# Layer norm, causal attention and a two-of-eight expert mixture with shared expert

A Trainium2 kernel in raw Bass, and a series of changes to it. Each change is traced through the code, then its result is given.

A setup block loads weights, builds constants and computes the layer-norm statistics of all sixteen batches. The attention block then runs one sixteen-step schedule per engine over a prologue, sixteen batches and a tail. The tensor engine computes score rows for maxima, score columns for the exponential, the value products and the transposes and projections listed in `PIECES`, which pass through the one PSUM tensor `ps_m`. Counting semaphores such as `rows_ready`, `exp_done` and the per-kind `ready` and `taken` order the engines and the DMAs issued by SP. Later stages route each token to two of eight experts, scatter the rows into slots, run the experts and combine them with a shared expert.

## The inputs

The reference program's inputs, by name, type and shape:

~~~text
L0_attn_x: float32 [16, 512, 256]
L0_attn_Wq: float32 [256, 256]
L0_attn_bq: float32 [256]
L0_attn_Wk: float32 [256, 256]
L0_attn_bk: float32 [256]
L0_attn_Wv: float32 [256, 256]
L0_attn_bv: float32 [256]
L0_attn_Wo: float32 [256, 256]
L0_attn_bo: float32 [256]
L0_attn_J_attn: float32 [16, 16, 16]
L0_attn_lambda_attn: float32 []
L0_ffn_ln_scale: float32 [256]
L0_ffn_ln_bias: float32 [256]
L0_ffn_gate_w: float32 [8, 256]
L0_ffn_Wg: float32 [8, 256, 512]
L0_ffn_Wu: float32 [8, 256, 512]
L0_ffn_Wd: float32 [8, 512, 256]
L0_ffn_sWg: float32 [256, 512]
L0_ffn_sWu: float32 [256, 512]
L0_ffn_sWd: float32 [512, 256]
~~~

## The kernel

This version passes the check below. Parts that the changes do not touch are left out, as marked.

~~~python
import concourse.bass as bass
from concourse import mybir
from contextlib import ExitStack
F32 = mybir.dt.float32
F32R = mybir.dt.float32r
BF16 = mybir.dt.bfloat16
I32 = mybir.dt.int32
ALU = mybir.AluOpType
ACT = mybir.ActivationFunctionType
AX = mybir.AxisListType
P = 128
NB, S, D = 16, 512, 256
H, HD = 16, 16
KT = D // P
TT = S // P
NT = NB * TT
HG = 4
G = H // HG
PG = P // HD
NE, INTER = 8, 512
IT = INTER // P
EPS = 1e-5
MASK = -1e30
NSLOT = 2 * NT + NE - 1
ZR = 3
LEAD = 7
STEPS = G * TT
STACK = 3 * 2 * HD
MROW = STACK
LOADS = 16 * 12
PROLOGUE, TAIL = -1, NB
SHARED_FIRST = 9
class Batch:
    def __init__(self, i, off):
        self.i, self.off = i, off
        self.v = off if isinstance(i, int) and i == 0 else i * 2 + off
        self.par = off % 2
        self.fixed = isinstance(i, int)
    def plus(self, k):
        return Batch(self.i, self.off + k)
    def half(self):
        return self.off // 2 if self.fixed else self.i + self.off // 2
    def at_least(self, n):
        return (not self.fixed) or self.off >= n
    def at_most(self, n):
        return (not self.fixed) or self.off <= n
def over_batches(eng, batch):
    batch(Batch(0, PROLOGUE))
    batch(Batch(0, 0))
    with eng.Fori(0, NB // 2 - 2) as i:
        batch(Batch(i, 1))
        batch(Batch(i, 2))
    for last in (NB - 3, NB - 2, NB - 1, TAIL):
        batch(Batch(0, last))
PIECES = [
    (0, 0, "xt", 0, 1), (0, 1, "xt", 1, 1),
    (1, 0, "ot", 3, -1), (1, 1, "mt", 1, 0),
    (2, 0, "k", 0, 1), (2, 1, "k", 1, 1),
    (3, 0, "q", 0, 1), (3, 1, "q", 1, 1),
    (4, 0, "qj", 0, 1), (4, 1, "qj", 1, 1),
    (5, 0, "ot", 0, 0), (5, 1, "mt", 2, 0),
    (6, 1, "v", 0, 1),
    (7, 1, "v", 1, 1),
    (8, 0, "ont", 0, -1),
    (9, 0, "ot", 1, 0), (9, 1, "mt", 3, 0),
    (10, 0, "ont", 1, -1),
    (11, 0, "out", 0, -1),
    (12, 0, "out", 1, -1),
    (13, 0, "ot", 2, 0), (13, 1, "mt", 0, 1),
    (14, 0, "gt", 0, -1), (14, 1, "gt", 1, -1),
    (15, 1, "lg", 0, -1),
]
PER_BATCH = {"xt": 2, "k": 2, "q": 2, "qj": 2, "v": 2, "mt": G, "ot": G, "ont": 2, "out": 2, "gt": 2, "lg": 1}
# ... lines 74 to 92 left out
def build(nc, x, wqT, bq, wkT, bk, wvT, bv, woT, bo, J, lam, lns, lnb, gwT, Wg, Wu, Wd, sWg, sWu, sWd, out):
    x_v = x.rearrange("b (t p) d -> b p t d", p=P)
    k_parts = nc.dram_tensor("k_parts", [2, 2, 2, H, HD, S], F32, kind="Internal").ap()
    q_parts = nc.dram_tensor("q_parts", [2, 2, 2, H, HD, S], F32, kind="Internal").ap()
    x1_d = nc.dram_tensor("x1_d", [NB, P, TT, D], F32, kind="Internal").ap()
    ys_d = nc.dram_tensor("ys_d", [NT, P, D], F32, kind="Internal").ap()
    xs_d = nc.dram_tensor("xs_d", [NSLOT * P, D], F32, kind="Internal").ap()
    yo_d = nc.dram_tensor("yo_d", [NSLOT * P, D], F32, kind="Internal").ap()
    top = ExitStack()
    with top:
        def sbt(ctx, name, shape, dt=F32):
            return ctx.enter_context(nc.sbuf_tensor(name, shape, dt))
# ... lines 105 to 111 left out
        xs_zeroed = top.enter_context(nc.semaphore("xs_zeroed"))
# ... lines 113 to 119 left out
def attention_stage(nc, ctx, sbt, x_v, wqT, bq, wkT, bk, wvT, bv, woT, bo, J, lam,
                    k_parts, q_parts, x1_d, xs_d, ident, ones, mv2, eps, xs_zeroed,
                    lns, lnb, gwT, gws, gwb, logits):
    def sb(name, shape, dt=F32):
        return sbt(ctx, name, shape, dt)
    def sem(name):
        return ctx.enter_context(nc.semaphore(name))
# ... lines 127 to 137 left out
    mask_bf = sb("mask_bf", [P, P], BF16)
    mv1 = sb("mv1", [P, NT, 2])
    rstd1 = sb("rstd1", [P, NT])
    st1 = sb("st1", [P, 2, TT, 6])
    zrows = sb("zrows", [P, ZR * D])
    pace_v = sb("pace_v", [1, 1])
    with nc.cleanup_on_exit(), ExitStack() as c1:
        mvt = sbt(c1, "mvt", [P, 2, TT, 2])
        gw = sbt(c1, "gw", [P, KT, NE])
        sc = sbt(c1, "ln_sc", [P, KT])
        bi = sbt(c1, "ln_bi", [P, KT])
        xs1 = sbt(c1, "xs1", [P, 4, TT, D])
        s_w = nc.alloc_semaphore("s_w")
        s_j = nc.alloc_semaphore("s_j")
        s_x = [nc.alloc_semaphore(f"s_x{r}") for r in range(4)]
        s_jz = nc.alloc_semaphore("s_jz")
        s_id0 = nc.alloc_semaphore("s_id0")
        s_id = nc.alloc_semaphore("s_id")
        s_st = nc.alloc_semaphore("s_st")
        s_ag = nc.alloc_semaphore("s_ag")
        s_cp = nc.alloc_semaphore("s_cp")
        s_ep = nc.alloc_semaphore("s_ep")
        s_sq = nc.alloc_semaphore("s_sq")
        block = c1.enter_context(nc.Block())
        @block.sync
        def _(sp):
            for r in range(4):
                sp.dma_start(xs1[:, r], x_v[r]).then_inc(s_x[r], 16)
            with sp.Fori(1, NB // 4) as i:
                for r in range(4):
                    sp.wait_ge(s_st, (i - 1) * 16 + 4 * r + 4)
                    sp.nop(nofuse=True)
                    sp.dma_start(xs1[:, r], x_v[bass.ds(i * 4 + r, 1)].rearrange("o p t d -> (o p) t d")).then_inc(s_x[r], 16)
            sp.wait_ge(s_w, 16 * 16)
            sp.nop(nofuse=True)
            sp.wait_ge(s_j, 16 * H)
            sp.nop(nofuse=True)
        @block.scalar
        def _(act):
            for t, src in ((wq, wqT), (wk, wkT), (wv, wvT), (wo, woT)):
                act.dma_start(t[:], src.rearrange("(k p) n -> p k n", p=P)).then_inc(s_w, 16)
            for g in range(2):
                for t, src in ((bq_c, bq), (bk_c, bk)):
                    act.dma_start(t[:, g:g + 1], src[g * P:(g + 1) * P].rearrange("(p o) -> p o", o=1)).then_inc(s_w, 16)
            act.dma_start(bv_b[:], bv.rearrange("(o n) -> o n", o=1).to_broadcast([P, D])).then_inc(s_w, 16)
            act.dma_start(bo_b[:], bo.rearrange("(o n) -> o n", o=1).to_broadcast([P, D])).then_inc(s_w, 16)
            act.dma_start(lam_b[:], lam.rearrange("(o n) -> o n", o=1).to_broadcast([P, 1])).then_inc(s_w, 16)
            act.dma_start(gw[:], gwT.rearrange("(k p) n -> p k n", p=P)).then_inc(s_w, 16)
            for k in range(KT):
                for t, src in ((sc, lns), (bi, lnb)):
                    act.dma_start(t[:, k:k + 1], src[k * P:(k + 1) * P].rearrange("(p o) -> p o", o=1)).then_inc(s_w, 16)
            act.wait_ge(s_jz, 1)
            for h in range(H):
                r = (h % PG) * HD
                act.dma_start(jb[r:r + HD, h // PG, r:r + HD], J[h]).then_inc(s_j, 16)
            act.wait_ge(s_ep, 1)
            act.wait_ge(s_cp, NB)
            nc.scalar.activation(rstd1[:], mv1[:, :, 1], ACT.Sqrt, bias=eps[:, 0:1]).then_inc(s_sq, 1)
        @block.gpsimd
        def _(pool):
            nc.gpsimd.memset(jb[:], 0.0).then_inc(s_jz, 1)
            nc.gpsimd.memset(zrows[:], 0.0)
            nc.gpsimd.memset(ident[:], 0.0).then_inc(s_id0, 1)
            nc.gpsimd.memset(ident_bf[:], 0.0).then_inc(s_id0, 1)
            nc.gpsimd.memset(mask_bf[:], 0.0).then_inc(s_id0, 1)
            nc.gpsimd.memset(ones[:], 1.0).then_inc(s_id0, 1)
            pool.wait_ge(s_id0, 4)
            for t in (ident, ident_bf):
                nc.gpsimd.affine_select(out=t[:], in_=t[:], compare_op=ALU.not_equal, fill=1.0, base=0,
                                        pattern=[[-1, P]], channel_multiplier=1).then_inc(s_id, 1)
            nc.gpsimd.affine_select(out=mask_bf[:], in_=mask_bf[:], compare_op=ALU.is_ge, fill=MASK, base=0,
                                    pattern=[[-1, P]], channel_multiplier=1).then_inc(s_id, 1)
            pool.wait_ge(s_w, 16 * 16)
            for k in range(KT):
                nc.gpsimd.tensor_scalar(gws[:, k], gw[:, k], sc[:, k:k + 1], None, ALU.mult)
                nc.gpsimd.tensor_scalar(gwb[:, k], gw[:, k], bi[:, k:k + 1], None, ALU.mult)
            pool.wait_ge(s_j, 16 * H)
            nc.gpsimd.tensor_scalar(jb[:], jb[:], lam_b[:, 0:1], None, ALU.mult).then_inc(s_id, 1)
        @block.vector
        def _(dve):
            nc.vector.memset(eps[:], EPS).then_inc(s_ep, 1)
            def stats(i, r, first):
                dve.wait_ge(s_x[r], i * 16 + 16 if not first else 16)
                for t in range(TT):
                    if not (first and r < 2):
                        dve.wait_ge(s_ag, (i * 16 if not first else 0) + 4 * r - 4)
                    nc.vector.bn_stats(st1[:, r % 2, t], xs1[:, r, t]).then_inc(s_st, 1)
                dve.wait_ge(s_st, (i * 16 if not first else 0) + 4 * r + TT)
                nc.vector.tensor_copy(pace_v[:], eps[0:1])
                for t in range(TT):
                    a = nc.vector.bn_aggr(mvt[:, r % 2, t], st1[:, r % 2, t])
                a.then_inc(s_ag, 4)
                dve.wait_ge(s_ag, (i * 16 if not first else 0) + 4 * r + TT)
                nc.vector.tensor_copy(mv1[:, 4 * r:4 * r + TT] if first else mv1[:, bass.ds(i * 16 + 4 * r, TT)], mvt[:, r % 2])\
                    .then_inc(s_cp, 1)
            for r in range(4):
                stats(0, r, True)
            with dve.Fori(1, NB // 4) as i:
                for r in range(4):
                    stats(i, r, False)
            dve.wait_ge(s_sq, 1)
            nc.vector.reciprocal(rstd1[:], rstd1[:])
    qs = sb("qs", [P, 6 * HG, S], F32R)
    ks = sb("ks", [P, 6 * HG, S], F32R)
    xn = sb("xn", [P, TT, D])
    xT = sb("xT", [P, KT, S])
    lin = sb("lin", [P, 2, S])
    th = sb("th", [P, 2, S])
    part = {n: sb("part_" + n, [P, 2, S], F32R) for n in ("kh", "kl", "th", "tl")}
    vt = sb("vt", [P, 2, TT, H, 2 * HD])
    probs = sb("probs", [P, 2, HG, S])
    mx = sb("mx", [P, 2, TT, HG])
    nm = sb("nm", [P, TT, P], F32R)
    mT = sb("mT", [P, S], F32R)
    osb = sb("osb", [P, S])
    rec = sb("rec", [P, TT, HG])
    on = sb("on", [P, 2, TT, D])
    onT = sb("onT", [P, KT, S])
# ... lines 256 to 259 left out
    ps_rows = [ctx.enter_context(nc.psum_tensor(f"ps_rows{r}", [P, S], F32)) for r in range(2)]
    ps_cols = [ctx.enter_context(nc.psum_tensor(f"ps_cols{r}", [P, 2, S], F32)) for r in range(2)]
    ps_o = ctx.enter_context(nc.psum_tensor("ps_o", [P, S], F32))
    ps_m = ctx.enter_context(nc.psum_tensor("ps_m", [P, S], F32))
# ... lines 264 to 287 left out
    stack23 = [sem(f"stack23_{r}") for r in range(2)]
    rec_ready = sem("rec_ready")
    x1_stored = [sem(f"x1_stored{r}") for r in range(2)]
    st2_ready = sem("st2_ready")
    mvs_ready = sem("mvs_ready")
    const_ready = sem("const_ready")
    def count(kind, j, b):
        return b.v * PER_BATCH[kind] + j + 1
    def unit(b, n):
        m = n + LEAD
        return b.plus(m // STEPS), (m % STEPS) // TT, m % TT
    block = ctx.enter_context(nc.Block())
    @block.tensor
    def _(pe):
        def piece(b, n, place):
            for kind, j, d, before in pieces_at(b, n, place):
# ... lines 304 to 331 left out
                elif kind == "ont":
                    pe.wait_ge(taken["ot"], count("ot", G - 1, d))
                    for t in range(TT):
                        mm = nc.tensor.transpose(ps_m[:, t * P:(t + 1) * P], on[:, d.par, t, j * P:(j + 1) * P], ident[:])
# ... lines 336 to 353 left out
        def rows(b, n, h):
            d, g, it = unit(b, n)
            if not (d.at_least(0) and d.at_most(NB - 1)):
                return
            first = d.fixed and d.off == 0 and g == 0 and it == 0 and h < 2
            if g != 1 and it == 0 and h == 0:
                if g == 0:
                    pe.wait_ge(stack01[d.par], (d.half() + 1) * LOADS)
                else:
                    pe.wait_ge(stack23[g - 2], (d.v + 1) * LOADS)
            if not first:
                pe.wait_ge(max_done, d.v * (STEPS * HG) + (g * TT + it) * HG + h - 1)
            hh = slot(d, g) + h
            bank = ps_rows[h % 2]
            nc.tensor.matmul(bank[:, 0:(it + 1) * P], qs[0:STACK, hh, it * P:(it + 1) * P],
                             ks[0:STACK, hh, 0:(it + 1) * P], start=True, stop=False)
            nc.tensor.matmul(bank[:, it * P:(it + 1) * P], ident_bf[:], mask_bf[:], start=False, stop=True)\
                .then_inc(rows_ready, 1)
        def cols(b, n, pair):
            g, jt = n // TT, n % TT
            if pair == 0 and jt == 0:
                pe.wait_ge(mrow_loaded, (b.v * G + g + 1) * 16 * HG)
            if not (b.fixed and b.off == 0 and n == 0):
                pe.wait_ge(exp_done, (b.v * STEPS + n) * 2 + pair - 1)
            for e in range(2):
                hh = slot(b, g) + 2 * pair + e
                mm = nc.tensor.matmul(ps_cols[pair][:, e, jt * P:S], ks[0:MROW + 2, hh, jt * P:(jt + 1) * P],
                                      qs[0:MROW + 2, hh, jt * P:S], start=True, stop=True)
            mm.then_inc(cols_ready, 1)
        def pv(b, n):
            g, jt = n // TT, n % TT
            pe.wait_ge(sel_done, b.v * STEPS + n + 1)
            if n == 0:
                pe.wait_ge(taken["v"], count("v", 1, b))
            if jt == 0 and not (b.fixed and b.off == 0 and g == 0):
                pe.wait_ge(o_taken, b.v * G + g)
            for h in range(HG):
                mm = nc.tensor.matmul(ps_o[2 * HD * h:2 * HD * (h + 1), jt * P:S], vt[:, b.par, jt, g * HG + h],
                                      probs[:, n % 2, h, jt * P:S], start=jt == 0, stop=jt == TT - 1)
            mm.then_inc(pv_done, 1)
        def batch(b):
            att = b.at_least(0) and b.at_most(NB - 1)
            for n in range(STEPS):
                rows(b, n, 0)
                if att:
                    cols(b, n, 0)
                rows(b, n, 1)
                piece(b, n, 0)
                rows(b, n, 2)
                if att:
                    cols(b, n, 1)
                rows(b, n, 3)
                if n > 0 and att:
                    pv(b, n - 1)
                if n == 0 and b.at_least(1):
                    pv(b.plus(-1), STEPS - 1)
                piece(b, n, 1)
        pe.wait_ge(const_ready, 3)
        over_batches(pe, batch)
    @block.scalar
    def _(act):
        def piece(b, n, place):
            for kind, j, d, _ in pieces_at(b, n, place):
                if kind == "xt":
                    act.wait_ge(ready[kind], count(kind, j, d))
                    nc.scalar.activation(xT[:, j], ps_m[:], ACT.Copy).then_inc(taken[kind], 1)
                elif kind in ("k", "q"):
                    c = 0 if kind == "k" else 2
                    act.wait_ge(taken[kind], count(kind, j, d))
                    if kind == "k":
                        if d.at_least(1):
                            act.wait_ge(ready["qj"], d.v * 2 + j - 1)
                    else:
                        act.wait_ge(tlo_done, d.v * 2 + 1 + j)
# ... lines 428 to 441 left out
                elif kind == "mt":
                    act.wait_ge(ready[kind], count(kind, j, d))
                    if j > 0 or d.at_least(1):
                        act.wait_ge(mrow_loaded, (d.v * G + j) * 16 * HG)
                    nc.scalar.activation(mT[0:2 * HG], ps_m[0:2 * HG], ACT.Copy).then_inc(taken[kind], 1)
                elif kind in ("ont", "gt"):
                    act.wait_ge(ready[kind], count(kind, j, d))
                    nc.scalar.activation(onT[:, j], ps_m[:], ACT.Copy).then_inc(taken[kind], 1)
        def exps(b, n, pair):
            g, jt = n // TT, n % TT
            act.wait_ge(cols_ready, (b.v * STEPS + n) * 2 + pair + 1)
            if pair == 0 and not (b.fixed and b.off == 0 and n < 2):
                act.wait_ge(pv_done, b.v * STEPS + n - 1)
            nc.scalar.activation(probs[:, n % 2, 2 * pair:2 * pair + 2, jt * P:S], ps_cols[pair][:, :, jt * P:S],
                                 ACT.Exp).then_inc(exp_done, 1)
        def o_copy(b, g):
            act.wait_ge(pv_done, b.v * STEPS + (g + 1) * TT)
            if g > 0 or b.at_least(1):
                act.wait_ge(ready["ot"], b.v * G + g)
            nc.scalar.activation(osb[:], ps_o[:], ACT.Copy).then_inc(o_taken, 1)
        def batch(b):
            att = b.at_least(0) and b.at_most(NB - 1)
            for n in range(STEPS):
                if att:
                    exps(b, n, 0)
                piece(b, n, 0)
                if att:
                    exps(b, n, 1)
                if n % TT == 0:
                    if n > 0 and att:
                        o_copy(b, n // TT - 1)
                    if n == 0 and b.at_least(1):
                        o_copy(b.plus(-1), G - 1)
                piece(b, n, 1)
        over_batches(act, batch)
    @block.vector
    def _(dve):
        def layer_norm(d):
            dve.wait_ge(x_loaded, (d.v + 1) * 16)
            for t in range(TT):
                if d.fixed:
                    m, r = mv1[:, d.off * TT + t, 0:1], rstd1[:, d.off * TT + t:d.off * TT + t + 1]
                else:
                    m = mv1[:, bass.ds(d.v * TT + t, 1), 0]
# ... lines 486 to 488 left out
        def maximum(b, n, h):
# ... lines 490 to 492 left out
            gb = g % 2
            dve.wait_ge(rows_ready, d.v * (STEPS * HG) + (g * TT + it) * HG + h + 1)
            nc.vector.tensor_reduce(mx[:, gb, it, h:h + 1], ps_rows[h % 2][:, 0:(it + 1) * P], AX.X, ALU.max)\
                .then_inc(max_done, 1)
            if it == TT - 1 and h == HG - 1:
                dve.wait_ge(max_done, d.v * (STEPS * HG) + (g + 1) * TT * HG)
                if g > 0 or d.at_least(1):
                    dve.wait_ge(ready["mt"], d.v * G + g)
                pair = nm[:, :, 0:2 * HG].rearrange("p t (h two) -> p t h two", two=2)
                nc.vector.tensor_scalar(pair[:, :, :, 0], mx[:, gb], -1.0, None, ALU.mult).then_inc(nmh_ready, 1)
# ... lines 503 to 506 left out
        def piece(b, n, place):
            for kind, j, d, _ in pieces_at(b, n, place):
# ... lines 509 to 531 left out
                elif kind == "ot":
                    pso = ps_m[:].rearrange("p (t h e) -> p t h e", t=TT, h=HG)
                    nc.vector.reciprocal(rec[:], pso[:, :, :, HD]).then_inc(rec_ready, 1)
                    dve.wait_ge(rec_ready, d.v * G + j + 1)
                    nc.vector.tensor_tensor(
# ... lines 537 to 548 left out
        def statistics(d, t):
            if t == 0 or t == 2:
                dve.wait_ge(taken["out"], count("out", t // 2, d))
            nc.vector.bn_stats(st2[:, t], xres[:, t]).then_inc(st2_ready, 1)
            if t == TT - 1:
                dve.wait_ge(st2_ready, (d.v + 1) * TT)
                nc.vector.tensor_copy(pace_v[:], eps[0:1])
                for k in range(TT):
                    s_ = nc.vector.bn_aggr(mvs[:, k], st2[:, k])
                s_.then_inc(mvs_ready, 1)
                dve.wait_ge(mvs_ready, d.v + 1)
                at = d.v * TT
                nc.vector.tensor_copy(mv2[:, at:at + TT] if d.fixed else mv2[:, bass.ds(at, TT)], mvs[:])
        def batch(b):
            for n in range(STEPS):
                maximum(b, n, 0)
                maximum(b, n, 1)
                piece(b, n, 0)
                maximum(b, n, 2)
                maximum(b, n, 3)
                piece(b, n, 1)
                if 11 <= n < 11 + TT and piece_exists(b, -1):
                    statistics(b.plus(-1), n - 11)
                if n == 9 and b.plus(2).at_most(NB - 1):
                    layer_norm(b.plus(2))
        layer_norm(Batch(0, 0))
        nc.vector.memset(nm[:].bitcast(F32), 0.0).then_inc(const_ready, 1)
        nc.vector.memset(vt[:, :, :, :, HD:2 * HD], 1.0).then_inc(const_ready, 1)
        over_batches(dve, batch)
    @block.gpsimd
    def _(pool):
        def piece(b, n, place):
            for kind, j, d, _ in pieces_at(b, n, place):
                if kind in ("k", "q"):
                    c = 0 if kind == "k" else 2
                    pool.wait_ge(hi_done, d.v * 4 + c + j + 1)
                    if kind == "q" or d.at_least(1):
                        pool.wait_ge(lin_out[j], (d.v * 2 + c // 2) * 32)
                    nc.gpsimd.tensor_tensor(part["kl"][:, j], lin[:, j], part["kh"][:, j].bitcast(F32), ALU.subtract)\
                        .then_inc(lo_done, 1)
                    if kind == "k":
                        pool.wait_ge(thi_done, d.v * 4 + j + 1)
                        if d.at_least(1):
                            pool.wait_ge(tan_out[j], d.v * 64)
                        nc.gpsimd.tensor_tensor(part["tl"][:, j], th[:, j], part["th"][:, j].bitcast(F32), ALU.subtract)\
                            .then_inc(tlo_done, 1)
        def select(b, n):
            jt = n % TT
            pool.wait_ge(exp_done, (b.v * STEPS + n) * 2 + 2)
            nc.gpsimd.tensor_tensor(pace[:, n % 2:n % 2 + 1], eps[0:1], eps[0:1], ALU.add)
            blk = probs[:, n % 2, :, jt * P:(jt + 1) * P]
            nc.gpsimd.affine_select(out=blk, in_=blk, compare_op=ALU.is_ge, fill=0.0, base=0,
                                    pattern=[[0, HG], [1, P]], channel_multiplier=-1).then_inc(sel_done, 1)
        def batch(b):
            att = b.at_least(0) and b.at_most(NB - 1)
            for n in range(STEPS):
                piece(b, n, 0)
                if att:
                    select(b, n)
                piece(b, n, 1)
                if n == 6 and piece_exists(b, -1):
                    d = b.plus(-1)
                    pool.wait_ge(xres_loaded, (d.v + 1) * 16)
                    nc.gpsimd.tensor_tensor(xres[:], xres[:], bo_b[:].unsqueeze(1).to_broadcast([P, TT, D]), ALU.add)\
                        .then_inc(xres_ready, 1)
        nc.gpsimd.memset(ks[MROW:P].bitcast(F32), 1.0).then_inc(const_ready, 1)
        over_batches(pool, batch)
    @block.sync
    def _(sp):
        assert NSLOT == (NB - 1) * ZR * ZR
        xs_z = xs_d.rearrange("(a p s) d -> a p (s d)", p=P, s=ZR)
        def store(d, kind, j, row, done, tile, out_sem):
            dram = k_parts if kind == "k" else q_parts
            sp.wait_ge(*done)
            sp.nop(nofuse=True)
            sp.dma_start(dram[d.par, row[0], row[1], j * PG:(j + 1) * PG].rearrange("h r t -> (h r) t"), part[tile][:, j].bitcast(F32))\
                .then_inc(out_sem[j], 16)
        def store_parts(d, kind, j):
            if kind == "k" and j == 0 and d.at_least(2):
                sp.wait_ge(stack23[1], (d.v - 1) * LOADS)
                sp.nop(nofuse=True)
            if kind in ("k", "q"):
                n = d.v * 4 + (0 if kind == "k" else 2) + j + 1
# ... lines 632 to 645 left out
        KEY_PARTS, QUERY_PARTS = (0, 1, 0), (0, 0, 1)
# ... lines 647 to 656 left out
        def load_queries01(d, side):
            for j in range(2):
                sp.wait_ge((lin_out, tan_out)[side][j], (d.v + 1) * 64)
                sp.nop(nofuse=True)
            load_stack(d, 0, 2, qs, q_parts, QUERY_PARTS, stack01[d.par], (side,))
        def load_group(d, g):
            if d.at_least(1):
                sp.wait_ge(cols_ready, ((d.v - 1) * STEPS + (g + 1) * TT) * 2)
                sp.nop(nofuse=True)
            load_stack(d, g, 1, ks, k_parts, KEY_PARTS, stack23[g - 2])
            load_stack(d, g, 1, qs, q_parts, QUERY_PARTS, stack23[g - 2])
        def max_rows(d, g):
            sp.wait_ge(taken["mt"], d.v * G + g + 1)
            sp.nop(nofuse=True)
            for h in range(HG):
                sp.dma_start(qs[MROW:MROW + 2, slot(d, g) + h].bitcast(F32), mT[2 * h:2 * h + 2, :].bitcast(F32)).then_inc(mrow_loaded, 16)
        def x_of(view, d):
            return view[d.off] if d.fixed else view[bass.ds(d.v, 1)].rearrange("o p t e -> (o p) t e")
        def batch(b):
            for n in range(STEPS):
                if n == 3 and b.plus(2).at_most(NB - 1):
                    sp.wait_ge(ready["xt"], (b.v + 2) * 2)
                    sp.nop(nofuse=True)
                    sp.dma_start(xn[:], x_of(x_v, b.plus(2))).then_inc(x_loaded, 16)
                if n == 0 and b.at_least(0) and b.at_most(NB - 1):
                    load_group(b, 3)
                for place in range(2):
                    for kind, j, d, _ in pieces_at(b, n, place):
                        if kind in ("k", "q", "qj"):
                            store_parts(d, kind, j)
                            if (kind, j) == ("q", 1):
                                load_keys01(d)
                            if (kind, j) == ("qj", 1):
                                load_queries01(d, 0)
                                load_queries01(d, 1)
                        elif kind == "mt":
                            max_rows(d, j)
                        elif kind == "out":
                            sp.wait_ge(taken["out"], count("out", j, d))
                            sp.nop(nofuse=True)
                            sp.dma_start(x_of(x1_d, d)[:, 2 * j:2 * j + 2], xres[:, 2 * j:2 * j + 2]).then_inc(x1_stored[j], 16)
                if n == 12 and b.plus(1).at_most(NB - 1):
                    load_group(b.plus(1), 2)
                if n in (9, 10, 11) and b.at_least(0) and b.at_most(NB - 2):
                    at = b.v * ZR + n - 9
                    dest = xs_z[at] if b.fixed else xs_z[bass.ds(at, 1)].rearrange("o p n -> (o p) n")
                    sp.dma_start(dest, zrows[:]).then_inc(xs_zeroed, 16)
                if n == 15 and b.at_least(0) and b.at_most(NB - 1):
                    if b.at_least(1):
                        sp.wait_ge(x1_stored[0], b.v * 16)
                        sp.nop(nofuse=True)
                        sp.wait_ge(x1_stored[1], b.v * 16)
                        sp.nop(nofuse=True)
                        sp.wait_ge(st2_ready, b.v * TT)
                        sp.nop(nofuse=True)
                        sp.wait_ge(ready["gt"], b.v * 2)
                        sp.nop(nofuse=True)
                    sp.dma_start(xres[:], x_of(x_v, b)).then_inc(xres_loaded, 16)
        sp.dma_start(xn[:], x_of(x_v, Batch(0, 0))).then_inc(x_loaded, 16)
        over_batches(sp, batch)
        for j in range(2):
            sp.wait_ge(x1_stored[j], NB * 16)
        sp.wait_ge(xs_zeroed, NSLOT // ZR * 16)
def moe_stages(nc, ctx, sbt, gws, gwb, logits, Wg, Wu, Wd, sWg, sWu, sWd, out,
               x1_d, ys_d, xs_d, yo_d, ident, ones, mv2, eps):
    pos = sbt(ctx, "pos", [P, NT, 2], I32)
    wgt = [sbt(ctx, f"wgt{r}", [P, NT]) for r in range(2)]
    slot_e = sbt(ctx, "slot_e", [1, NSLOT], I32)
    rstd2 = sbt(ctx, "rstd2", [P, NT])
    shared_weights = (sWg, sWu, sWd)
    with ExitStack() as c:
        xall = sbt(c, "xall", [P, NT, D])
        with nc.cleanup_on_exit(), ExitStack() as c1:
            route_stage(nc, c1, sbt, x1_d, xall, ones, mv2, eps, rstd2, logits, gws, gwb, pos, wgt, slot_e)
        with ExitStack() as c1:
            scatter_stage(nc, c1, sbt, shared_weights, x1_d, xall, ys_d, xs_d, ident, mv2, rstd2, pos)
    with ExitStack() as c:
        expert_stage(nc, c, sbt, Wg, Wu, Wd, xs_d, yo_d, ident, slot_e)
    with ExitStack() as c:
        combine_stage(nc, c, sbt, shared_weights, x1_d, yo_d, ys_d, out, ident, mv2, rstd2, pos, wgt)
PART_PAIRS = ((0, 0), (0, 1), (1, 0))
class SharedExpert:
    def __init__(self, nc, ctx, sbt, tag, base, count, weights, x1_d, ys_d, ident, mv2, rstd2):
        def sb(name, shape, dt=F32):
            return sbt(ctx, name + tag, shape, dt)
        def sem(name):
            return ctx.enter_context(nc.semaphore(name + tag))
# ... lines 744 to 757 left out
        self.ps_t = [ctx.enter_context(nc.psum_tensor(f"ps_t{r}" + tag, [P, S], F32)) for r in range(2)]
        self.ps_g = [ctx.enter_context(nc.psum_tensor(f"ps_g{r}" + tag, [P, S], F32)) for r in range(2)]
        self.ps_u = [ctx.enter_context(nc.psum_tensor(f"ps_u{r}" + tag, [P, S], F32)) for r in range(2)]
        self.ps_y = [ctx.enter_context(nc.psum_tensor(f"ps_y{r}" + tag, [P, 2, D], F32)) for r in range(2)]
# ... lines 762 to 829 left out
    def gate_up(self, pe, s, i):
# ... lines 831 to 833 left out
        for w, bank, freed, done in ((self.wg, self.ps_g, self.sg_ready, self.g_ready),
# ... lines 835 to 841 left out
            mm.then_inc(done, 1)
    def down(self, pe, s):
        nc = self.nc
        pe.wait_ge(self.h_lo, s.v * IT + IT)
        for j in range(2):
            if s.at_least(1):
                pe.wait_ge(self.y_taken, s.v * 2 + j - 1)
            for tt in range(2):
                t = 2 * j + tt
                for at, (hp, wp) in enumerate(PART_PAIRS):
                    for i in range(IT):
                        mm = nc.tensor.matmul(self.ps_y[j][:, tt], self.hT[:, s.par, hp, i, t * P:(t + 1) * P], self.wd[:, wp, i],
                                              start=at == 0 and i == 0, stop=at == 2 and i == IT - 1)
            mm.then_inc(self.y_ready, 1)
# ... lines 856 to 952 left out
def route_stage(nc, ctx, sbt, x1_d, xall, ones, mv2, eps, rstd2, logits, gws, gwb, pos, wgt, slot_e):
    def sb(name, shape, dt=F32):
        return sbt(ctx, name, shape, dt)
    def sem(name):
        return nc.alloc_semaphore(name)
# ... lines 958 to 978 left out
    ps_s = ctx.enter_context(nc.psum_tensor("ps_s", [P, 2, NE], F32))
    ps_r = ctx.enter_context(nc.psum_tensor("ps_r", [P, NT, NE], F32))
    ps_n = ctx.enter_context(nc.psum_tensor("ps_n", [P, NT, NE], F32))
# ... lines 982 to 996 left out
    def _(pe):
        for c, w in enumerate((gws, gwb)):
            for k in range(KT):
                mm = nc.tensor.matmul(ps_s[:, c], ones[:], w[:, k], start=k == 0, stop=k == KT - 1)
        mm.then_inc(sums_ready, 1)
        pe.wait_ge(chosen, 1)
        pe.wait_ge(lower_ready, 1)
        nc.tensor.matmul(ps_r[:].rearrange("p t e -> p (t e)"), lower[:], rank[:].rearrange("p t e -> p (t e)"), start=True, stop=True)
        nc.tensor.matmul(ps_n[:].rearrange("p t e -> p (t e)"), ones[:], rank[:].rearrange("p t e -> p (t e)"), start=True, stop=True)\
            .then_inc(ranked, 1)
    @block.scalar
    def _(act):
        nc.scalar.activation(rstd2[:], mv2[:, :, 1], ACT.Sqrt, bias=eps[:, 0:1]).then_inc(root, 1)
        act.wait_ge(v3_ready, 1)
        nc.scalar.activation(rr[:], v3[:], ACT.Sqrt, bias=eps[:, 0:1]).then_inc(root, 1)
        act.wait_ge(exp_in, 1)
        nc.scalar.activation(prob[:], a[:], ACT.Exp).then_inc(exp_out, 1)
    @block.gpsimd
    def _(pool):
        nc.gpsimd.memset(lower[:], 1.0).then_inc(filled, 1)
        pool.wait_ge(filled, 1)
        nc.gpsimd.affine_select(out=lower[:], in_=lower[:], compare_op=ALU.is_gt, fill=0.0, base=0,
                                pattern=[[1, P]], channel_multiplier=-1).then_inc(lower_ready, 1)
        nc.gpsimd.iota(desc[:], pattern=[[-1, NE]], base=NE, channel_multiplier=0,
                       allow_small_or_imprecise_dtypes=True).then_inc(iotas, 1)
        nc.gpsimd.iota(start[:], pattern=[[P, NSLOT]], base=0, channel_multiplier=0,
                       allow_small_or_imprecise_dtypes=True).then_inc(iotas, 1)
    @block.sync
    def _(sp):
        x1_v = x1_d.rearrange("b p t d -> p b t d")
        n = NB // 4
        for c in range(4):
            sp.dma_start(xall[:, c * n * TT:(c + 1) * n * TT].rearrange("p (b t) d -> p b t d", t=TT), x1_v[:, c * n:(c + 1) * n])\
                .then_inc(x_loaded, 16)
        sp.wait_ge(x_loaded, 4 * 16)
# ... lines 1032 to 1105 left out
def scatter_stage(nc, ctx, sbt, shared_weights, x1_d, xall, ys_d, xs_d, ident, mv2, rstd2, pos):
    FIRST, RING = SHARED_FIRST, 2 * TT
    idx = [sbt(ctx, f"idx{q}", [P, 2], I32) for q in range(RING)]
    row = [sbt(ctx, f"row{q}", [P, D]) for q in range(RING)]
    staged = ctx.enter_context(nc.semaphore("staged"))
    normed = ctx.enter_context(nc.semaphore("normed"))
    scattered = [ctx.enter_context(nc.semaphore(f"scattered{q}")) for q in range(RING)]
# ... lines 1113 to 1118 left out
    def _(sp):
        se.load_in(sp, Batch(0, 0))
        se.load_weights(sp)
        se.load_in(sp, Batch(0, 1))
        se.load(sp, Batch(0, 0))
        se.load(sp, Batch(0, 1))
        se.load_in(sp, Batch(0, 2))
        def step(s):
            se.store(sp, s.plus(-1))
            if s.at_least(1):
                se.load(sp, s.plus(1))
                if s.at_most(FIRST - 3):
                    se.load_in(sp, s.plus(2))
        rounds(sp, step)
        for r in range(2):
            for j in range(2):
                sp.wait_ge(se.y_stored[r][j], (FIRST + 1 - r) // 2 * 16)
    @block.tensor
    def _(pe):
        se.transposes(pe, Batch(0, 0))
        pe.wait_ge(se.w_lo, 3)
        rounds(pe, lambda s: se.tensor_round(pe, s))
    @block.scalar
    def _(act):
        se.split_weights_hi(act)
        se.copies(act, Batch(0, 0))
        rounds(act, lambda s: se.scalar_round(act, s))
    @block.vector
    def _(dve):
        se.norm(dve, Batch(0, 0))
        se.split_weights_lo(dve)
        se.lower_rows(dve, Batch(0, 0))
        se.norm(dve, Batch(0, 1))
        def norm_tile(s, c):
            at = s.v * 2 * TT + c
            k = slice(at, at + 1) if s.fixed else bass.ds(at, 1)
            tile = xall[:, at] if s.fixed else xall[:, k].rearrange("p o e -> p (o e)")
            mean = mv2[:, at, 0:1] if s.fixed else mv2[:, k, 0]
            if s.at_least(1) or c >= RING:
                dve.wait_ge(scattered[c % RING], (s.v * 2 * TT // RING + c // RING if s.fixed else s.v * (2 * TT // RING) + c // RING) * 32)
            nc.vector.tensor_scalar(row[c % RING][:], tile, mean, rstd2[:, k], ALU.subtract, ALU.mult).then_inc(normed, 1)
        def step(s):
            for i in range(IT):
                if s.at_most(NB // 2 - 1):
                    norm_tile(s, 2 * i)
                    norm_tile(s, 2 * i + 1)
                se.vector_unit(dve, s, i)
        rounds(dve, step)
# ... lines 1167 to 1193 left out
def expert_stage(nc, ctx, sbt, Wg, Wu, Wd, xs_d, yo_d, ident, slot_e):
    def sb(name, shape, dt=F32):
        return sbt(ctx, name, shape, dt)
    def sem(name):
        return ctx.enter_context(nc.semaphore(name))
    GU = KT * INTER
# ... lines 1200 to 1212 left out
    ps_x = ctx.enter_context(nc.psum_tensor("ps_x", [P, KT, P], F32))
    ps_g = ctx.enter_context(nc.psum_tensor("ps_ge", [P, INTER], F32))
    ps_u = ctx.enter_context(nc.psum_tensor("ps_ue", [P, INTER], F32))
    ps_h = ctx.enter_context(nc.psum_tensor("ps_h", [P, IT, P], F32))
    ps_y = [ctx.enter_context(nc.psum_tensor(f"ps_ye{r}", [P, D], F32)) for r in range(2)]
    PARTS = 6
# ... lines 1219 to 1241 left out
    def over_slots(eng, step):
# ... lines 1243 to 1247 left out
        for s in range(NSLOT - 2, NSLOT + 2):
            step(Batch(0, s))
    def exists(s):
        return s.at_least(0) and s.at_most(NSLOT - 1)
    def rows_of(view, s):
        return view[s.off] if s.fixed else view[bass.ds(s.v, 1)].rearrange("o p d -> (o p) d")
    @block.sync
    def _(sp):
        for r in range(2):
            sp.dma_start(xr[:, r], xs_v[r]).then_inc(x_loaded[r], 16)
        def step(s):
            if exists(s) and s.at_most(NSLOT - 3):
                sp.wait_ge(tx_ready, s.v + 1)
                sp.nop(nofuse=True)
                sp.dma_start(xr[:, s.par], rows_of(xs_v, s.plus(2))).then_inc(x_loaded[s.par], 16)
            if exists(s.plus(-2)):
                d = s.plus(-2)
                sp.wait_ge(y_taken, d.v + 1)
                sp.nop(nofuse=True)
                sp.dma_start(rows_of(yo_v, d), y[:, d.par]).then_inc(y_stored[d.par], 16)
        over_slots(sp, step)
        for r in range(2):
            sp.wait_ge(y_stored[r], (NSLOT + 1 - r) // 2 * 16)
    @block.gpsimd
    def _(pool):
        def load(e):
            for m, src in enumerate((Wg, Wu, Wd)):
                pool.dma_start(w_in[:, m].rearrange("p (k n) -> p k n", k=KT if m < 2 else IT),
                               src[e].rearrange("(k p) n -> p k n", p=P)).then_inc(w_loaded, 16)
        load(0)
        for e in range(1, NE):
            pool.wait_ge(w_ready, e * PARTS)
            load(e)
            pool.wait_ge(w_loaded, (e + 1) * 3 * 16)
            for m in range(3):
                nc.gpsimd.tensor_copy(w_hi[:, e, m], w_in[:, m]).then_inc(p_hi, 1)
            pool.wait_ge(p_hi, e * 3)
            for m in range(3):
                nc.gpsimd.tensor_tensor(w_lo[:, e, m], w_in[:, m], w_hi[:, e, m].bitcast(F32), ALU.subtract)\
                    .then_inc(w_ready, 2)
    @block.tensor
    def _(pe):
        def expert(s):
            at = slot_e[0:1, s.off:s.off + 1] if s.fixed else slot_e[0:1, bass.ds(s.v, 1)]
            return pe.value_load(at, min_val=0, max_val=NE - 1)
# ... lines 1293 to 1322 left out
            if s.at_least(1):
                for taken_by in (hh_ready, hl_ready):
                    pe.wait_ge(taken_by, s.v)
            for k in range(IT):
                mm = nc.tensor.transpose(ps_h[:, k], h[:, s.par, k * P:(k + 1) * P], ident[:])
            mm.then_inc(th_ready, 1)
        def down(s):
            e = expert(s)
            if s.at_least(2):
                pe.wait_ge(y_taken, s.v - 1)
            product(ps_y[s.par][:], IT, h_hi[:, s.par], h_lo[:, s.par], h_bf[:, s.par], 2, e,
                    (hh_ready, hb_ready, hl_ready), s.v + 1).then_inc(y_ready, 1)
        def step(s):
            if exists(s):
                e = expert(s)
                gate(s, e)
            if exists(s.plus(-1)):
                turn_hidden(s.plus(-1))
            if exists(s.plus(-2)):
                down(s.plus(-2))
            if s.at_most(NSLOT - 2):
                turn_rows(s.plus(1))
            if exists(s):
                up(s, e)
        turn_rows(Batch(0, 0))
        over_slots(pe, step)
    @block.scalar
    def _(act):
# ... lines 1351 to 1357 left out
        def step(s):
            if exists(s):
                act.wait_ge(g_ready, s.v + 1)
                if s.at_least(2):
# ... lines 1362 to 1411 left out
def combine_stage(nc, ctx, sbt, shared_weights, x1_d, yo_d, ys_d, out, ident, mv2, rstd2, pos, wgt):
    def sem(name):
        return ctx.enter_context(nc.semaphore(name))
    BASE = SHARED_FIRST
    ROUNDS = NB // 2
# ... lines 1417 to 1471 left out
    def _(pe):
        se.transposes(pe, Batch(0, 0))
        pe.wait_ge(se.w_lo, 3)
        rounds(pe, lambda s: se.tensor_round(pe, s))
    @block.scalar
    def _(act):
        se.split_weights_hi(act)
        se.copies(act, Batch(0, 0))
        rounds(act, lambda s: se.scalar_round(act, s))
# ... lines 1481 to 1526 left out
def kernel(**inputs):
# ... lines 1528 to 1537 left out
    for name in ins:
# ... lines 1539 to 1545 left out
        args.append(nc.dram_tensor(f"in_{name}_dram", a.shape, _mybir.dt.from_np(a.dtype), kind="ExternalInput").ap())
    args.append(nc.dram_tensor("out_0_dram", (NB, S, D), F32, kind="ExternalOutput").ap())
# ... lines 1548 to 1551 left out
~~~

## The check

Each version is built for the chip and then run in the instruction-level simulator with its race detector on. The run must end, and the outputs must be finite and agree with the reference within bounds. A version can fail by a data race (a PSUM bank conflict among them), a semaphore race, a deadlock, NaN or inf, wrong values, a read of memory that it has not written, or a refusal by the build. The simulator fills memory that was never written with NaN and refuses most reads of bytes that still belong to an earlier tile.

## Change 1, to the kernel above

This one passes the check and is taken as given; a later change starts from it.

~~~diff
--- before.py
+++ after.py
@@ -291,6 +291,13 @@
     st2_ready = sem("st2_ready")
     mvs_ready = sem("mvs_ready")
     const_ready = sem("const_ready")
+    ring_loaded = [sem(f"ring_loaded{r}") for r in range(4)]
+    st1_ready = sem("st1_ready")
+    mv1_ready = sem("mv1_ready")
+    root1 = sem("root1")
+    rstd1_ready = sem("rstd1_ready")
+    ring = [probs[:, r // 2, r % 2 * 2:r % 2 * 2 + 2].rearrange("p h s -> p (h s)").rearrange("p (t d) -> p t d", t=TT)
+            for r in range(4)]
     def count(kind, j, b):
         return b.v * PER_BATCH[kind] + j + 1
     def unit(b, n):
@@ -394,6 +401,8 @@
         def batch(b):
             att = b.at_least(0) and b.at_most(NB - 1)
             for n in range(STEPS):
+                if b.fixed and b.off == PROLOGUE and n == 8:
+                    pe.wait_ge(const_ready, 2)
                 rows(b, n, 0)
                 if att:
                     cols(b, n, 0)
~~~

## Change 2, on top of change 1

~~~diff
--- before.py
+++ after.py
@@ -23,6 +23,7 @@
 MASK = -1e30
 NSLOT = 2 * NT + NE - 1
 ZR = 3
+EARLY = 4
 LEAD = 7
 STEPS = G * TT
 STACK = 3 * 2 * HD
@@ -142,7 +143,6 @@
     zrows = sb("zrows", [P, ZR * D])
     pace_v = sb("pace_v", [1, 1])
     with nc.cleanup_on_exit(), ExitStack() as c1:
-        mvt = sbt(c1, "mvt", [P, 2, TT, 2])
         gw = sbt(c1, "gw", [P, KT, NE])
         sc = sbt(c1, "ln_sc", [P, KT])
         bi = sbt(c1, "ln_bi", [P, KT])
@@ -161,13 +161,8 @@
         block = c1.enter_context(nc.Block())
         @block.sync
         def _(sp):
-            for r in range(4):
+            for r in range(EARLY):
                 sp.dma_start(xs1[:, r], x_v[r]).then_inc(s_x[r], 16)
-            with sp.Fori(1, NB // 4) as i:
-                for r in range(4):
-                    sp.wait_ge(s_st, (i - 1) * 16 + 4 * r + 4)
-                    sp.nop(nofuse=True)
-                    sp.dma_start(xs1[:, r], x_v[bass.ds(i * 4 + r, 1)].rearrange("o p t d -> (o p) t d")).then_inc(s_x[r], 16)
             sp.wait_ge(s_w, 16 * 16)
             sp.nop(nofuse=True)
             sp.wait_ge(s_j, 16 * H)
@@ -191,8 +186,8 @@
                 r = (h % PG) * HD
                 act.dma_start(jb[r:r + HD, h // PG, r:r + HD], J[h]).then_inc(s_j, 16)
             act.wait_ge(s_ep, 1)
-            act.wait_ge(s_cp, NB)
-            nc.scalar.activation(rstd1[:], mv1[:, :, 1], ACT.Sqrt, bias=eps[:, 0:1]).then_inc(s_sq, 1)
+            act.wait_ge(s_ag, EARLY * TT)
+            nc.scalar.activation(rstd1[:, 0:EARLY * TT], mv1[:, 0:EARLY * TT, 1], ACT.Sqrt, bias=eps[:, 0:1]).then_inc(s_sq, 1)
         @block.gpsimd
         def _(pool):
             nc.gpsimd.memset(jb[:], 0.0).then_inc(s_jz, 1)
@@ -216,27 +211,17 @@
         @block.vector
         def _(dve):
             nc.vector.memset(eps[:], EPS).then_inc(s_ep, 1)
-            def stats(i, r, first):
-                dve.wait_ge(s_x[r], i * 16 + 16 if not first else 16)
+            for r in range(EARLY):
+                dve.wait_ge(s_x[r], 16)
+                if r >= 2:
+                    dve.wait_ge(s_ag, (r - 1) * TT)
                 for t in range(TT):
-                    if not (first and r < 2):
-                        dve.wait_ge(s_ag, (i * 16 if not first else 0) + 4 * r - 4)
                     nc.vector.bn_stats(st1[:, r % 2, t], xs1[:, r, t]).then_inc(s_st, 1)
-                dve.wait_ge(s_st, (i * 16 if not first else 0) + 4 * r + TT)
-                nc.vector.tensor_copy(pace_v[:], eps[0:1])
+                dve.wait_ge(s_st, (r + 1) * TT)
                 for t in range(TT):
-                    a = nc.vector.bn_aggr(mvt[:, r % 2, t], st1[:, r % 2, t])
-                a.then_inc(s_ag, 4)
-                dve.wait_ge(s_ag, (i * 16 if not first else 0) + 4 * r + TT)
-                nc.vector.tensor_copy(mv1[:, 4 * r:4 * r + TT] if first else mv1[:, bass.ds(i * 16 + 4 * r, TT)], mvt[:, r % 2])\
-                    .then_inc(s_cp, 1)
-            for r in range(4):
-                stats(0, r, True)
-            with dve.Fori(1, NB // 4) as i:
-                for r in range(4):
-                    stats(i, r, False)
+                    nc.vector.bn_aggr(mv1[:, r * TT + t], st1[:, r % 2, t]).then_inc(s_ag, 1)
             dve.wait_ge(s_sq, 1)
-            nc.vector.reciprocal(rstd1[:], rstd1[:])
+            nc.vector.reciprocal(rstd1[:, 0:EARLY * TT], rstd1[:, 0:EARLY * TT])
     qs = sb("qs", [P, 6 * HG, S], F32R)
     ks = sb("ks", [P, 6 * HG, S], F32R)
     xn = sb("xn", [P, TT, D])
@@ -401,8 +386,6 @@
         def batch(b):
             att = b.at_least(0) and b.at_most(NB - 1)
             for n in range(STEPS):
-                if b.fixed and b.off == PROLOGUE and n == 8:
-                    pe.wait_ge(const_ready, 2)
                 rows(b, n, 0)
                 if att:
                     cols(b, n, 0)
@@ -471,6 +454,9 @@
         def batch(b):
             att = b.at_least(0) and b.at_most(NB - 1)
             for n in range(STEPS):
+                if b.fixed and b.off == PROLOGUE and n == 14:
+                    act.wait_ge(mv1_ready, NB - EARLY)
+                    nc.scalar.activation(rstd1[:, EARLY * TT:], mv1[:, EARLY * TT:, 1], ACT.Sqrt, bias=eps[:, 0:1]).then_inc(root1, 1)
                 if att:
                     exps(b, n, 0)
                 piece(b, n, 0)
@@ -568,8 +554,24 @@
                 dve.wait_ge(mvs_ready, d.v + 1)
                 at = d.v * TT
                 nc.vector.tensor_copy(mv2[:, at:at + TT] if d.fixed else mv2[:, bass.ds(at, TT)], mvs[:])
+        def statistics1(k):
+            dve.wait_ge(ring_loaded[k % 4], (k // 4 + 1) * 16)
+            if k >= 2:
+                dve.wait_ge(mv1_ready, k - 1)
+            for t in range(TT):
+                nc.vector.bn_stats(st1[:, k % 2, t], ring[k % 4][:, t]).then_inc(st1_ready, 1)
+            dve.wait_ge(st1_ready, (k + 1) * TT)
+            for t in range(TT):
+                a = nc.vector.bn_aggr(mv1[:, (EARLY + k) * TT + t], st1[:, k % 2, t])
+            a.then_inc(mv1_ready, 1)
         def batch(b):
             for n in range(STEPS):
+                if b.fixed and b.off == PROLOGUE and n < NB - EARLY:
+                    statistics1(n)
+                if b.fixed and b.off == 0 and n == 0:
+                    dve.wait_ge(root1, 1)
+                    nc.vector.reciprocal(rstd1[:, EARLY * TT:], rstd1[:, EARLY * TT:]).then_inc(rstd1_ready, 1)
+                    dve.wait_ge(rstd1_ready, 1)
                 maximum(b, n, 0)
                 maximum(b, n, 1)
                 piece(b, n, 0)
@@ -683,6 +685,9 @@
             return view[d.off] if d.fixed else view[bass.ds(d.v, 1)].rearrange("o p t e -> (o p) t e")
         def batch(b):
             for n in range(STEPS):
+                if b.fixed and b.off == PROLOGUE and n < NB - EARLY - 4:
+                    sp.wait_ge(st1_ready, (n + 1) * TT)
+                    sp.dma_start(ring[n % 4], x_v[EARLY + 4 + n]).then_inc(ring_loaded[n % 4], 16)
                 if n == 3 and b.plus(2).at_most(NB - 1):
                     sp.wait_ge(ready["xt"], (b.v + 2) * 2)
                     sp.nop(nofuse=True)
@@ -722,6 +727,8 @@
                         sp.nop(nofuse=True)
                     sp.dma_start(xres[:], x_of(x_v, b)).then_inc(xres_loaded, 16)
         sp.dma_start(xn[:], x_of(x_v, Batch(0, 0))).then_inc(x_loaded, 16)
+        for q in range(4):
+            sp.dma_start(ring[q], x_v[EARLY + q]).then_inc(ring_loaded[q], 16)
         over_batches(sp, batch)
         for j in range(2):
             sp.wait_ge(x1_stored[j], NB * 16)
~~~

The change keeps layer-norm statistics for the first `EARLY` batches in the setup block and computes the other twelve during the prologue, through `ring` views of `probs`. Two things are to be checked: whether every `ring` read by `statistics1` ends before a DMA or `exps` overwrites those bytes of `probs`, and whether `mv1` and `rstd1` are complete for each batch before `layer_norm` reads them.

SP fills the four `ring` views with batches 4 to 7. In prologue step n below 8 it sends batch 8 + n into `ring[n % 4]` after `sp.wait_ge(st1_ready, (n + 1) * TT)`. The four `bn_stats` of `statistics1(n)` raise `st1_ready` to exactly that count, after DVE's wait on `ring_loaded[n % 4]`, so each reload follows its reads and each semaphore has one DMA in flight. DVE's step k needs SP's step k - 4, so no circle forms. `exps` starts in batch 0, behind ACT's step 14 wait for `mv1_ready` at 12, which the aggregation of k = 11 gives after `st1_ready` reached 48.

The setup block completes columns 0 to 15 of `mv1` and `rstd1`, batches 0 to 3. `statistics1` writes columns 16 to 63; its one increment per four `bn_aggr` suffices because VectorE's queue is strict FIFO (the Trainium skill, "PSUM — Partial Sum Buffer"). ACT takes the roots, and DVE inverts them in batch 0, step 0, then awaits `rstd1_ready`. `layer_norm` runs two batches ahead at step 9, so column 16 is first read in batch 2.

Verdict: it passes the check.

Result: the version passed the check.

## Change 3, on top of change 2

~~~diff
--- before.py
+++ after.py
@@ -58,9 +58,9 @@
     (1, 0, "ot", 3, -1), (1, 1, "mt", 1, 0),
     (2, 0, "k", 0, 1), (2, 1, "k", 1, 1),
     (3, 0, "q", 0, 1), (3, 1, "q", 1, 1),
-    (4, 0, "qj", 0, 1), (4, 1, "qj", 1, 1),
-    (5, 0, "ot", 0, 0), (5, 1, "mt", 2, 0),
-    (6, 1, "v", 0, 1),
+    (4, 0, "qj", 0, 1),
+    (5, 0, "ot", 0, 0), (5, 1, "qj", 1, 1),
+    (6, 0, "mt", 2, 0), (6, 1, "v", 0, 1),
     (7, 1, "v", 1, 1),
     (8, 0, "ont", 0, -1),
     (9, 0, "ot", 1, 0), (9, 1, "mt", 3, 0),
@@ -142,20 +142,21 @@
     st1 = sb("st1", [P, 2, TT, 6])
     zrows = sb("zrows", [P, ZR * D])
     pace_v = sb("pace_v", [1, 1])
+    ks = sb("ks", [P, 6 * HG, S], F32R)
     with nc.cleanup_on_exit(), ExitStack() as c1:
         gw = sbt(c1, "gw", [P, KT, NE])
         sc = sbt(c1, "ln_sc", [P, KT])
         bi = sbt(c1, "ln_bi", [P, KT])
-        xs1 = sbt(c1, "xs1", [P, 4, TT, D])
+        xs1 = sbt(c1, "xs1", [P, EARLY, TT, D])
         s_w = nc.alloc_semaphore("s_w")
         s_j = nc.alloc_semaphore("s_j")
-        s_x = [nc.alloc_semaphore(f"s_x{r}") for r in range(4)]
+        s_x = [nc.alloc_semaphore(f"s_x{r}") for r in range(EARLY)]
+        s_kz = nc.alloc_semaphore("s_kz")
         s_jz = nc.alloc_semaphore("s_jz")
         s_id0 = nc.alloc_semaphore("s_id0")
         s_id = nc.alloc_semaphore("s_id")
         s_st = nc.alloc_semaphore("s_st")
         s_ag = nc.alloc_semaphore("s_ag")
-        s_cp = nc.alloc_semaphore("s_cp")
         s_ep = nc.alloc_semaphore("s_ep")
         s_sq = nc.alloc_semaphore("s_sq")
         block = c1.enter_context(nc.Block())
@@ -191,12 +192,12 @@
         @block.gpsimd
         def _(pool):
             nc.gpsimd.memset(jb[:], 0.0).then_inc(s_jz, 1)
-            nc.gpsimd.memset(zrows[:], 0.0)
+            nc.gpsimd.memset(zrows[:], 0.0).then_inc(s_id0, 1)
             nc.gpsimd.memset(ident[:], 0.0).then_inc(s_id0, 1)
             nc.gpsimd.memset(ident_bf[:], 0.0).then_inc(s_id0, 1)
             nc.gpsimd.memset(mask_bf[:], 0.0).then_inc(s_id0, 1)
             nc.gpsimd.memset(ones[:], 1.0).then_inc(s_id0, 1)
-            pool.wait_ge(s_id0, 4)
+            pool.wait_ge(s_id0, 5)
             for t in (ident, ident_bf):
                 nc.gpsimd.affine_select(out=t[:], in_=t[:], compare_op=ALU.not_equal, fill=1.0, base=0,
                                         pattern=[[-1, P]], channel_multiplier=1).then_inc(s_id, 1)
@@ -223,7 +224,6 @@
             dve.wait_ge(s_sq, 1)
             nc.vector.reciprocal(rstd1[:, 0:EARLY * TT], rstd1[:, 0:EARLY * TT])
     qs = sb("qs", [P, 6 * HG, S], F32R)
-    ks = sb("ks", [P, 6 * HG, S], F32R)
     xn = sb("xn", [P, TT, D])
     xT = sb("xT", [P, KT, S])
     lin = sb("lin", [P, 2, S])
@@ -386,6 +386,8 @@
         def batch(b):
             att = b.at_least(0) and b.at_most(NB - 1)
             for n in range(STEPS):
+                if b.fixed and b.off == PROLOGUE and n == 8:
+                    pe.wait_ge(const_ready, 2)
                 rows(b, n, 0)
                 if att:
                     cols(b, n, 0)
@@ -400,7 +402,6 @@
                 if n == 0 and b.at_least(1):
                     pv(b.plus(-1), STEPS - 1)
                 piece(b, n, 1)
-        pe.wait_ge(const_ready, 3)
         over_batches(pe, batch)
     @block.scalar
     def _(act):
@@ -622,7 +623,6 @@
                     pool.wait_ge(xres_loaded, (d.v + 1) * 16)
                     nc.gpsimd.tensor_tensor(xres[:], xres[:], bo_b[:].unsqueeze(1).to_broadcast([P, TT, D]), ALU.add)\
                         .then_inc(xres_ready, 1)
-        nc.gpsimd.memset(ks[MROW:P].bitcast(F32), 1.0).then_inc(const_ready, 1)
         over_batches(pool, batch)
     @block.sync
     def _(sp):
~~~

The change moves two `PIECES` entries, allocates `ks` earlier, removes its gpsimd memset, and replaces the tensor engine's opening `const_ready` wait with one for 2 at prologue step 8. Two things are to be checked: whether rows `MROW` and `MROW + 1` of `ks` hold 1.0 when `cols` reads them, and whether the `ps_m` hand-offs still match on all engines in the new order.

`STACK` is 3 * 2 * 16 = 96, so `MROW` is 96 and `cols` reads `ks[0:MROW + 2, ...]`, partitions 0 to 97. The key stack fills 96 of them: three entries of `KEY_PARTS`, two sides, `HD` = 16 rows. Partitions 96 and 97 hold the ones that multiply the rows `max_rows` puts into `qs[MROW:MROW + 2]`. In the version it starts from, `nc.gpsimd.memset(ks[MROW:P].bitcast(F32), 1.0)` wrote them. The diff deletes that line and moves only the allocation; the new `s_kz` is attached to no write.

The `ps_m` order holds. Every engine walks `pieces_at` over the same list, with still two `qj` and four `mt` per batch. Group 2's maxima end at step 4, its `mt` stands at step 6, and its `cols` start at step 8.

The two DVE increments of `const_ready` satisfy the wait for 2, so nothing stops the schedule earlier. Prologue `rows` calls read only `ks[0:STACK]`. The first `cols`, in batch 0 at step 0, loads 98 partitions of `ks` as its stationary operand, and two of them were never written.

Verdict: it reads memory that it has not written, or goes out of bounds.

Result: the version read memory that it had not written, or went out of bounds.

~~~text
RuntimeError: Attempt to read data for sbuf tensor ks (id: 30) accessed memory that's partially uninitialized
~~~

## Change 4, on top of change 2

~~~diff
--- before.py
+++ after.py
@@ -30,7 +30,7 @@
 MROW = STACK
 LOADS = 16 * 12
 PROLOGUE, TAIL = -1, NB
-SHARED_FIRST = 9
+SHARED_FIRST = 10
 class Batch:
     def __init__(self, i, off):
         self.i, self.off = i, off
@@ -142,20 +142,21 @@
     st1 = sb("st1", [P, 2, TT, 6])
     zrows = sb("zrows", [P, ZR * D])
     pace_v = sb("pace_v", [1, 1])
+    ks = sb("ks", [P, 6 * HG, S], F32R)
     with nc.cleanup_on_exit(), ExitStack() as c1:
         gw = sbt(c1, "gw", [P, KT, NE])
         sc = sbt(c1, "ln_sc", [P, KT])
         bi = sbt(c1, "ln_bi", [P, KT])
-        xs1 = sbt(c1, "xs1", [P, 4, TT, D])
+        xs1 = sbt(c1, "xs1", [P, EARLY, TT, D])
         s_w = nc.alloc_semaphore("s_w")
         s_j = nc.alloc_semaphore("s_j")
-        s_x = [nc.alloc_semaphore(f"s_x{r}") for r in range(4)]
+        s_x = [nc.alloc_semaphore(f"s_x{r}") for r in range(EARLY)]
+        s_kz = nc.alloc_semaphore("s_kz")
         s_jz = nc.alloc_semaphore("s_jz")
         s_id0 = nc.alloc_semaphore("s_id0")
         s_id = nc.alloc_semaphore("s_id")
         s_st = nc.alloc_semaphore("s_st")
         s_ag = nc.alloc_semaphore("s_ag")
-        s_cp = nc.alloc_semaphore("s_cp")
         s_ep = nc.alloc_semaphore("s_ep")
         s_sq = nc.alloc_semaphore("s_sq")
         block = c1.enter_context(nc.Block())
@@ -191,17 +192,21 @@
         @block.gpsimd
         def _(pool):
             nc.gpsimd.memset(jb[:], 0.0).then_inc(s_jz, 1)
-            nc.gpsimd.memset(zrows[:], 0.0)
+            nc.gpsimd.memset(zrows[:], 0.0).then_inc(s_id0, 1)
             nc.gpsimd.memset(ident[:], 0.0).then_inc(s_id0, 1)
             nc.gpsimd.memset(ident_bf[:], 0.0).then_inc(s_id0, 1)
             nc.gpsimd.memset(mask_bf[:], 0.0).then_inc(s_id0, 1)
             nc.gpsimd.memset(ones[:], 1.0).then_inc(s_id0, 1)
-            pool.wait_ge(s_id0, 4)
+            pool.wait_ge(s_id0, 5)
             for t in (ident, ident_bf):
                 nc.gpsimd.affine_select(out=t[:], in_=t[:], compare_op=ALU.not_equal, fill=1.0, base=0,
                                         pattern=[[-1, P]], channel_multiplier=1).then_inc(s_id, 1)
             nc.gpsimd.affine_select(out=mask_bf[:], in_=mask_bf[:], compare_op=ALU.is_ge, fill=MASK, base=0,
                                     pattern=[[-1, P]], channel_multiplier=1).then_inc(s_id, 1)
+            pool.wait_ge(s_id, 3)
+            pool.wait_ge(s_jz, 1)
+            nc.gpsimd.memset(ks[MROW:P].bitcast(F32), 1.0).then_inc(s_kz, 1)
+            pool.wait_ge(s_kz, 1)
             pool.wait_ge(s_w, 16 * 16)
             for k in range(KT):
                 nc.gpsimd.tensor_scalar(gws[:, k], gw[:, k], sc[:, k:k + 1], None, ALU.mult)
@@ -223,7 +228,6 @@
             dve.wait_ge(s_sq, 1)
             nc.vector.reciprocal(rstd1[:, 0:EARLY * TT], rstd1[:, 0:EARLY * TT])
     qs = sb("qs", [P, 6 * HG, S], F32R)
-    ks = sb("ks", [P, 6 * HG, S], F32R)
     xn = sb("xn", [P, TT, D])
     xT = sb("xT", [P, KT, S])
     lin = sb("lin", [P, 2, S])
@@ -622,7 +626,6 @@
                     pool.wait_ge(xres_loaded, (d.v + 1) * 16)
                     nc.gpsimd.tensor_tensor(xres[:], xres[:], bo_b[:].unsqueeze(1).to_broadcast([P, TT, D]), ALU.add)\
                         .then_inc(xres_ready, 1)
-        nc.gpsimd.memset(ks[MROW:P].bitcast(F32), 1.0).then_inc(const_ready, 1)
         over_batches(pool, batch)
     @block.sync
     def _(sp):
@@ -1342,20 +1345,21 @@
             for k in range(IT):
                 mm = nc.tensor.transpose(ps_h[:, k], h[:, s.par, k * P:(k + 1) * P], ident[:])
             mm.then_inc(th_ready, 1)
-        def down(s):
-            e = expert(s)
+        def down(s, e):
             if s.at_least(2):
                 pe.wait_ge(y_taken, s.v - 1)
             product(ps_y[s.par][:], IT, h_hi[:, s.par], h_lo[:, s.par], h_bf[:, s.par], 2, e,
                     (hh_ready, hb_ready, hl_ready), s.v + 1).then_inc(y_ready, 1)
         def step(s):
+            if exists(s.plus(-2)):
+                e_down = expert(s.plus(-2))
             if exists(s):
                 e = expert(s)
                 gate(s, e)
             if exists(s.plus(-1)):
                 turn_hidden(s.plus(-1))
             if exists(s.plus(-2)):
-                down(s.plus(-2))
+                down(s.plus(-2), e_down)
             if s.at_most(NSLOT - 2):
                 turn_rows(s.plus(1))
             if exists(s):
~~~

The change moves the `ks` memset into the setup block under `s_kz`, sets `SHARED_FIRST` to 10, and loads the expert index for `down` at the start of `step`. Two things are to be checked: whether the increments of `const_ready` add up to what the tensor engine awaits before `over_batches`, and whether `e_down` still holds its own slot's expert when `down` runs.

In the version it starts from, three instructions raise `const_ready`: DVE's memsets of `nm` and `vt`, and Pool's `nc.gpsimd.memset(ks[MROW:P].bitcast(F32), 1.0).then_inc(const_ready, 1)`. The diff deletes the third and puts the memset in the setup block with `.then_inc(s_kz, 1)`. Two increments remain, while the tensor engine's `pe.wait_ge(const_ready, 3)` before `over_batches` is untouched.

`e_down` is loaded under the same `exists(s.plus(-2))` that guards `down`, from that slot's entry of `slot_e`. The version it starts from already keeps `e` across the load inside `down` until `up(s, e)`, so a loaded index survives a later load. That place holds, but it lies in `expert_stage`, after the attention block.

The semaphore stops at 2, so the tensor engine never enters its prologue and issues no transposes. ACT's first `xt` piece waits for `ready["xt"]` at `count("xt", 0, d)` = 1, which needs those transposes in `ps_m`. The `k` projection therefore never appears, and Pool's first `k` piece waits for `hi_done` at 1. Every engine depends on the tensor engine, and the third increment it needs has been removed, so the kernel deadlocks.

Verdict: it deadlocks.

Result: the version deadlocked.

~~~text
DeadlockException: Deadlock detected!
simulate(): machine quiescent with 20 timeline(s) still parked — deadlock:
  core 0 I-15122: parked on DeviceAcquire { device: Engine { engine: Activation, component: WAIT_STAGE }, role: OTHER, parts: DeviceParts { mask: 65535, mode: 0 } }
  core 0 I-206: parked on SemWait { wait: SyncWait { sync_type: semaphore, id: 155, ant_name: Some("const_ready"), wait_mode: sem_ge_imm, wait_value: Some(3), wait_reg: None }, receive_overhead_ns: 12 }
  core 0 I-3880: parked on SemWait { wait: SyncWait { sync_type: semaphore, id: 111, ant_name: Some("xt_ready"), wait_mode: sem_ge_imm, wait_value: Some(1), wait_reg: None }, receive_overhead_ns: 8 }
  core 0 I-3882: parked on DeviceAcquire { device: Engine { engine: Activation, component: WAIT_STAGE }, role: OTHER, parts: DeviceParts { mask: 65535, mode: 0 } }
[cut]
~~~
